# A change to a kernel

A Trainium2 kernel in Tile. Each change is traced through the code before it is run; then its result is given, and at the end why.

## The inputs

From the reference program:

~~~python
kernel_name = 'mk_conv_preact_d2_conv_nchw768_32eb48'
~~~

The reference program's inputs, by name, type and shape:

~~~text
x: float32 [2, 768, 64, 64]
L0_conv_in_proj_w: float32 [1536, 768]
L0_conv_conv_w: float32 [1536, 1, 3, 3]
L0_conv_conv_b: float32 [1536]
L0_conv_x_proj_w: float32 [56, 1536]
L0_conv_dt_w: float32 [1, 1536, 48]
L0_conv_dt_b: float32 [1, 1536]
L0_conv_A_log: float32 [1, 1536, 4]
L0_conv_D_param: float32 [1, 1536]
L0_conv_ln_g: float32 [1536]
L0_conv_ln_b: float32 [1536]
L0_conv_out_proj_w: float32 [768, 1536]
L1_conv_W_qkv: float32 [768, 768]
L1_conv_W_out: float32 [768, 768]
L1_conv_temp: float32 [12, 1]
~~~

## The kernel

This version passes the check below. Parts that the changes do not touch are left out, as marked.

~~~python
from contextlib import ExitStack
import concourse.bass as bass
import concourse.tile as tile
from concourse import mybir
from concourse._compat import with_exitstack
F32 = mybir.dt.float32
AF = mybir.ActivationFunctionType
ALU = mybir.AluOpType
AX = mybir.AxisListType
PSUM = bass.MemoryType.PSUM
DRAM = bass.MemoryType.DRAM
P = 128
NB, DM, H, W = 2, 768, 64, 64
L = H * W
DI = 2 * DM
R = DM // 16
NS = 4
RX = R + 2 * NS
KM = DM // P
KI = DI // P
G = 32
GC = DM // G
HEADS = 12
HD = DM // HEADS
EPS = 1e-5
TR = 8
TL = TR * W
NT = H // TR
NI = NB * NT
NQ0 = NI * KI
QL = 512
NQ = L // QL
NB4 = QL // P
PC_W, PC_A, PC_D, PC_CB, PC_DB, PC_G, PC_B, PC_N = 0, 9, 13, 14, 15, 16, 17, 18
EXPLN_SET = "natural_log_exp_and_others"
SILU_SET = "silu_and_others"
SOFTPLUS_SET = "softplus"
DMA_TAPS = (0, 2)
PE_TAPS = (1,)
AHEAD = 15
BEHIND = 12
N_SLOT = AHEAD + BEHIND + 9 + 9 + 2
N_MORE = 29
N_TAIL = BEHIND + 3 + AHEAD + 2
XD2 = 64
XM = XD2 + R
def group_norm_stats(nc, pool, ps_tile, mv, gavg, gsel, mean, rstd):
    def group_average(src, dst):
        pg = ps_tile("pg")
        for k in range(KM):
            nc.tensor.matmul(pg[:G, 0:1], gavg[:, k, :], src[:, k : k + 1], start=(k == 0), stop=(k == KM - 1))
        gs = pool.tile([G, 1], F32, tag="gn_g", name="gs")
        nc.vector.tensor_copy(gs, pg[:G, 0:1])
        pb = ps_tile("pb")
        for k in range(KM):
            nc.tensor.matmul(pb[:, k : k + 1], gsel[:, k, :], gs, start=True, stop=True)
        nc.vector.tensor_copy(dst, pb[:, :KM])
    cm = pool.tile([P, KM], F32, tag="gn_cm", name="cm")
    nc.vector.tensor_copy(cm, mv[:, :, 0])
    group_average(cm, mean)
    d = pool.tile([P, KM], F32, tag="gn_d", name="d")
    nc.vector.tensor_sub(d, cm, mean)
    nc.vector.tensor_mul(d, d, d)
    nc.vector.tensor_add(d, d, mv[:, :, 1])
    var = pool.tile([P, KM], F32, tag="gn_var", name="var")
    group_average(d, var)
    nc.vector.tensor_scalar_add(var, var, EPS)
    sd = pool.tile([P, KM], F32, tag="gn_sd", name="sd")
    nc.scalar.activation(sd, var, AF.Sqrt)
    nc.vector.reciprocal(rstd, sd)
@with_exitstack
def both_layers(
    ctx, tc, nc, consts, x, in_wP, xp_wP, dt_wP, out_wT, pc_in, comb_in, pick_in, xsum_in, gavg_in, gsel_in, wo_dr, bc_dr, x1, stats1,
    qkvP, woutP, temp_c, hcol_in, hsel_in, esel_in, out
):
    ident, ones, eps_c = consts
    wp = ctx.enter_context(tc.tile_pool(name="l0w", bufs=1))
    right = ExitStack()
    r0 = right.enter_context(tc.tile_pool(name="l0r", bufs=1, side="right"))
    pc = wp.tile([P, KI, PC_N], F32, name="pc")
    nc.sync.dma_start(pc, pc_in)
    comb = wp.tile([P, 2, P], F32, name="comb")
    nc.sync.dma_start(comb, comb_in)
    xsum = r0.tile([P, XM], F32, name="xsum")
    nc.sync.dma_start(xsum, xsum_in)
    pick = wp.tile([2, P + 1], F32, name="pick")
    nc.sync.dma_start(pick, pick_in)
    xp_w = r0.tile([P, KI, XD2], F32, name="xp_w")
    dt_w = r0.tile([XM, KI // 2, P], F32, name="dt_w")
    neg_a = r0.tile([P, KI, NS], F32, name="neg_a")
    bias_o = wp.tile([P, KM], F32, name="bias_o")
    xscale = [wp.tile([P, KM], F32, name=f"xscale{b}") for b in range(NB)]
    xbias = [wp.tile([P, KM], F32, name=f"xbias{b}") for b in range(NB)]
    xv = [x[b].rearrange("(k p) h w -> p k (h w)", p=P) for b in range(NB)]
    gp = ctx.enter_context(tc.tile_pool(name="l0gn", bufs=1))
    st_in = [gp.tile([P, KM, L // 512, 6], F32, name="st_in")] * NB
    mv_in = [gp.tile([P, KM, 2], F32, name=f"mv_in{b}") for b in range(NB)]
    xs_bufs = [r0.tile([P, TR + 2, W + 2], F32, name=f"xs{j}") for j in range(2)]
    carry = [r0.tile([P, 2, W], F32, name=f"carry{c}") for c in range(KI)]
    state = [r0.tile([P, NS], F32, name=f"state{c}") for c in range(KI)]
    zeros = r0.tile([P, W + 2], F32, name="zeros")
    nc.gpsimd.memset(zeros, 0.0)
    for xs in xs_bufs:
        nc.gpsimd.memset(xs, 0.0)
    for c in range(KI):
        nc.gpsimd.memset(carry[c][:, 0, :], 0.0)
    xd = r0.tile([XM, TL], F32, name="xd")
    rs = wp.tile([P, TL], F32, name="rs")
    slots = [wp.tile([P, TL], F32, name=f"u{j}") for j in range(N_SLOT)]
    def take():
        return slots.pop(0)
    give = slots.append
    wst = ctx.enter_context(tc.tile_pool(name="l0s", bufs=5))
    wk = ctx.enter_context(tc.tile_pool(name="l0wk", bufs=2))
    psA = ctx.enter_context(tc.tile_pool(name="l0_psa", bufs=1, space=PSUM))
    psC = ctx.enter_context(tc.tile_pool(name="l0_psc", bufs=1, space=PSUM))
    psZ = ctx.enter_context(tc.tile_pool(name="l0_psz", bufs=1, space=PSUM))
    psX = ctx.enter_context(tc.tile_pool(name="l0_psx", bufs=1, space=PSUM))
    psO = ctx.enter_context(tc.tile_pool(name="l0_pso", bufs=1, space=PSUM))
    psS = ctx.enter_context(tc.tile_pool(name="l0_pss", bufs=1, space=PSUM))
    acc = psC.tile([P, 512], F32, tag="acc", name="acc_mark")
    nc.tensor.matmul(acc, ident, xs_bufs[0][:, :TR, :W], start=True, stop=True)
    pieces = {}
    def gn_load(b, v):
        k, h = divmod(v, L // 512)
        if b == 0:
            pieces[b, v] = take()
        else:
            tag, bufs = (("delta", 3), ("sq", 3), ("du", 2))[v % 8 // 3]
            pieces[b, v] = wk.tile([P, 512], F32, tag=tag, name=f"xg{b}_{v}", bufs=bufs)
        nc.sync.dma_start(pieces[b, v], xv[b][:, k, h * 512 : (h + 1) * 512])
    def gn_piece(b, v):
        k, h = divmod(v, L // 512)
        piece = pieces.pop((b, v))
        nc.vector.bn_stats(st_in[b][:, k, h, :], piece)
        if b == 0:
            give(piece)
    def gn_finish(b):
        for k in range(KM):
            nc.vector.bn_aggr(mv_in[b][:, k, :], st_in[b][:, k, :, :])
        gavg = wst.tile([P, KM, G], F32, tag="w", name=f"gavg{b}")
        nc.sync.dma_start(gavg, gavg_in)
        gsel = wst.tile([G, KM, P], F32, tag="w", name=f"gsel{b}")
        nc.sync.dma_start(gsel, gsel_in)
        mean = gp.tile([P, KM], F32, name=f"xmean{b}")
        group_norm_stats(
            nc, gp, lambda name: psZ.tile([P, 512], F32, tag="pz", name=f"{name}{b}"), mv_in[b], gavg, gsel, mean, xscale[b]
        )
        nc.vector.tensor_scalar_mul(stats1[b][:, :, 2 * NT], mv_in[b][:, :, 0], -1.0)
        nc.vector.tensor_mul(xbias[b], mean, xscale[b])
        nc.vector.tensor_scalar_mul(xbias[b], xbias[b], -1.0)
    HM = DM // 2
    def out_weights_load(sp):
        wg = sp.tile([P, KI, DM], F32, name="wg")
        for k in range(0, KI, 3):
            nc.sync.dma_start(wg[:, k : k + 3, :], out_wT[k * P : (k + 3) * P, :].rearrange("(k p) m -> p k m", p=P))
        return wg
    def out_weights(sp, wg):
        gb = psO.tile([P, 2, 512], F32, tag="po", name="pgb")
        for e in range(2):
            for k in range(KI):
                nc.tensor.matmul(
                    gb[:2, e, :HM], pc[:, k, PC_G : PC_B + 1], wg[:, k, e * HM : (e + 1) * HM], start=(k == 0), stop=(k == KI - 1)
                )
        rows = sp.tile([2, 2, HM], F32, name="gb_rows")
        nc.scalar.copy(rows, gb[:2, :, :HM])
        rv = rows.rearrange("r e m -> r (e m)")
        pb = psS.tile([P, 512], F32, tag="st", name="pbo")
        for m in range(KM):
            nc.tensor.matmul(pb[:, m : m + 1], rv[:, m * P : (m + 1) * P], pick[:, P : P + 1], start=True, stop=True)
        nc.scalar.copy(bias_o, pb[:, :KM])
        wm = psO.tile([P, 2, 512], F32, tag="po", name="pwm")
        for e in range(2):
            nc.tensor.matmul(wm[:, e, :HM], pick[:, :P], rows[:, e, :], start=True, stop=True)
        wmean = sp.tile([P, 2, HM], F32, name="wmean")
# ... lines 176 to 179 left out
    def out_weights_store(wg, k):
        nc.sync.dma_start(
            wo_dr[:, k // 3, :, k % 3, :].rearrange("q p m -> p q m"), wg[:, k, :].rearrange("p (q m) -> p q m", m=2 * P)
        )
    us, deltas, dus, sqs, tms = {}, {}, {}, {}, {}
    xts, x0s, wis, wos, pas, accs, dgs, pxs, pzs, sts, pos, xrs = {}, {}, {}, {}, {}, {}, {}, {}, {}, {}, {}, {}
    def where(n):
        i, c = divmod(n, KI)
        return i, c, i // NT, i % NT
    def load_x(i, k):
        b, t = divmod(i, NT)
        xt = take()
        n = min(TL, L - W - t * TL)
        nc.sync.dma_start(xt[:, :n], xv[b][:, k, W + t * TL : W + t * TL + n])
        if n < TL and b + 1 < NB:
            nc.sync.dma_start(xt[:, n:], xv[b + 1][:, k, : TL - n])
        xts[i, k] = xt
    def norm_x(i, k):
        b, t = divmod(i, NT)
        n = min(TL, L - W - t * TL)
        for bb, c in ((b, slice(0, n)), (b + 1, slice(n, TL))):
            if bb < NB and c.start < TL:
                nc.scalar.activation(
                    xts[i, k][:, c], xts[i, k][:, c], AF.Identity, bias=xbias[bb][:, k : k + 1], scale=xscale[bb][:, k : k + 1]
                )
    def load_wi(n):
        w = wst.tile([P, KM, P], F32, tag="w", name=f"wi{n}")
        nc.sync.dma_start(w, in_wP[n % KI])
        wis[n] = w
    def load_wo(g):
        r = g % KI
        w = wst.tile([P, 3, 2 * P], F32, tag="w", name=f"wo{g}")
        nc.sync.dma_start(w, wo_dr[r // 4, r % 4])
        wos[g] = w
    def row0(n):
        if n == 0:
            x0s["tile"] = take()
            x0s[0] = x0s["tile"][:, : KM * W].rearrange("p (k w) -> p k w", w=W)
            nc.sync.dma_start(x0s[0], xv[0][:, :, :W])
            for k in range(KM):
                nc.scalar.activation(
                    x0s[0][:, k, :], x0s[0][:, k, :], AF.Identity, bias=xbias[0][:, k : k + 1], scale=xscale[0][:, k : k + 1]
                )
        p0 = psZ.tile([P, 512], F32, tag="pz", name=f"pa0_{n}")
        for k in range(KM):
            nc.tensor.matmul(p0[:, :W], wis[n][:, k, :], x0s[0][:, k, :], start=(k == 0), stop=(k == KM - 1))
        nc.scalar.copy(carry[n][:, 1, :], p0[:, :W])
        if n == KI - 1:
            give(x0s.pop("tile"))
    def in_proj(n):
        i, c, b, t = where(n)
        nn = TL if t < NT - 1 or b + 1 < NB else TL - W
        w = wis.pop(n)
        pa = psA.tile([P, 512], F32, tag="psa", name=f"pa{n}")
        for k in range(KM):
            nc.tensor.matmul(pa[:, :nn], w[:, k, :], xts[i, k][:, :nn], start=(k == 0), stop=(k == KM - 1))
        pas[n] = pa
        if c == KI - 1:
            for k in range(KM):
                give(xts.pop((i, k)))
    def in_proj_evict(n):
        i, c, b, t = where(n)
        pa = pas.pop(n)
        xs = xs_bufs[n % 2]
        nr = TR if t < NT - 1 else TR - 1
        nc.scalar.copy(xs[:, 0:2, 1 : W + 1], carry[c])
        nc.scalar.copy(xs[:, 2 : 2 + nr, 1 : W + 1], pa[:, : nr * W].rearrange("p (h w) -> p h w", w=W))
        if t < NT - 1:
            nc.scalar.copy(carry[c], pa[:, (TR - 2) * W :].rearrange("p (h w) -> p h w", w=W))
        else:
            nc.scalar.copy(xs[:, TR + 1, :], zeros)
            if b + 1 < NB:
                nc.scalar.copy(carry[c][:, 0, :], zeros[:, :W])
                nc.scalar.copy(carry[c][:, 1, :], pa[:, (TR - 1) * W :])
    def dma_taps(a):
        return DMA_TAPS if a >= AHEAD else ()
    def diag(a):
        c = a % KI
        dg = wk.tile([P, len(PE_TAPS), P], F32, tag="dg", name=f"dg{a}")
        for q, j in enumerate(PE_TAPS):
            nc.scalar.activation(dg[:, q, :], ident, AF.Copy, scale=pc[:, c, PC_W + j : PC_W + j + 1])
        dgs[a] = dg
    def tap_act(a):
        acc = psC.tile([P, 512], F32, tag="acc", name=f"acc{a}")
        nc.scalar.activation(
            acc.rearrange("p (h w) -> p h w", w=W), xs_bufs[a % 2][:, 1 : 1 + TR, 1 : 1 + W], AF.Copy,
            scale=pc[:, a % KI, PC_W + 4 : PC_W + 5],
        )
        accs[a] = acc
    def taps_act(a):
        xs, c = xs_bufs[a % 2], a % KI
        tms[a] = (tm_bufs[a % 2], tm_bufs[2])
        for tm, j in zip(tms[a], DMA_TAPS):
            dy, dx = divmod(j, 3)
            nc.scalar.activation(
                tm.rearrange("p (h w) -> p h w", w=W), xs[:, dy : dy + TR, dx : dx + W], AF.Copy,
                scale=pc[:, c, PC_W + j : PC_W + j + 1],
            )
    def taps_dma_sum(a):
        nc.gpsimd.dma_start(*tms[a], accum_op=ALU.add)
    def taps_dma(a):
        nc.gpsimd.dma_start(us[a], tms.pop(a)[0], accum_op=ALU.add)
    def taps_pe(a):
        xs, dg = xs_bufs[a % 2], dgs.pop(a)
        for q, j in enumerate(PE_TAPS):
            dy, dx = divmod(j, 3)
            nc.tensor.matmul(
                accs[a], dg[:, q, :], xs[:, dy : dy + TR, dx : dx + W], start=False, stop=(q == len(PE_TAPS) - 1),
                skip_group_check=True,
            )
    def taps_dve(a):
        c = a % KI
        taps = [j for j in range(9) if j != 4 and j not in PE_TAPS + dma_taps(a)]
        xs, acc = xs_bufs[a % 2], accs.pop(a).rearrange("p (h w) -> p h w", w=W)
        u = take()
        us[a] = u
        for j in taps:
            dy, dx = divmod(j, 3)
            dst = u.rearrange("p (h w) -> p h w", w=W) if j == taps[-1] else acc
            nc.vector.scalar_tensor_tensor(
                dst, xs[:, dy : dy + TR, dx : dx + W], pc[:, c, PC_W + j : PC_W + j + 1], acc, ALU.mult, ALU.add
            )
    def silu(a):
        nc.scalar.activation(us[a], us[a], AF.Silu, bias=pc[:, a % KI, PC_CB : PC_CB + 1])
    def x_proj_pair(a):
        i, c, b, t = where(a)
        if c == 0:
            pxs[i] = psX.tile([P, 512], F32, tag="px", name=f"px{i}")
        for e in range(2):
            nc.tensor.matmul(
                pxs[i][e * XD2 : (e + 1) * XD2, :], xp_w[:, c + e, :], us[a + e], start=(c == 0), stop=(c == KI - 2)
            )
    def x_halves(i):
        xe = wk.tile([P, TL], F32, tag="o", name=f"xe{i}", bufs=1)
        nc.scalar.copy(xe, pxs.pop(i))
        pxs["halves"] = xe
    def x_sum(i):
        px = psX.tile([P, 512], F32, tag="px", name=f"pxs{i}")
        nc.tensor.matmul(px[:XM, :], xsum, pxs.pop("halves"), start=True, stop=True)
        pxs["sum"] = px
    def x_dbl(i):
        nc.scalar.copy(xd, pxs.pop("sum")[:XM, :])
        nc.sync.dma_start(bc_dr[i], xd[R : R + 2 * NS, :])
    def load_bc(i, h):
        nc.sync.dma_start(bc[:, h * NS : (h + 1) * NS, :], bc_dr[i][h * NS : (h + 1) * NS, :].partition_broadcast(P))
    def dt_pair(g):
        pz = psZ.tile([P, 2, 512], F32, tag="pz", name=f"pz{g}")
        for e in range(2):
            r = slice(e * XD2, e * XD2 + R)
            nc.tensor.matmul(pz[:, e, :], dt_w[r, (g % KI) // 2, :], xd[r, :], start=True, stop=True)
        pzs[g] = pz
    def softplus_pair(g):
        pz = pzs.pop(g)
        for e in range(2):
            deltas[g + e] = wk.tile([P, TL], F32, tag="delta", name=f"dl{g + e}", bufs=3)
            nc.scalar.activation(deltas[g + e], pz[:, e, :], AF.Softplus, bias=pc[:, (g + e) % KI, PC_DB : PC_DB + 1])
    def exps(g):
        c = g % KI
        for n in range(NS):
            nc.scalar.activation(das[g % 2][:, n, 1:], deltas[g], AF.Exp, scale=neg_a[:, c, n : n + 1])
    def du(g):
        dus[g] = wk.tile([P, TL], F32, tag="du", name=f"du{g}")
        nc.gpsimd.tensor_mul(dus[g], deltas.pop(g), us[g])
    def sum1(g):
        da = das[g % 2]
        nc.gpsimd.tensor_add(da[:, 0:2, 1:], da[:, 0:2, 1:], da[:, 2:4, 1:])
    def sum2(g):
        da = das[g % 2]
        nc.gpsimd.tensor_add(ysum, da[:, 0, 1:], da[:, 1, 1:])
    def d_times_u(g):
        nc.scalar.activation(us[g], us[g], AF.Copy, scale=pc[:, g % KI, PC_D : PC_D + 1])
    def y_dma(g):
        nc.gpsimd.dma_start(us[g], ysum, accum_op=ALU.add)
    def scan(g):
        i, c, b, t = where(g)
        nc.vector.tensor_mul(s[:, :, 1:], dus.pop(g).unsqueeze(1).to_broadcast([P, NS, TL]), bc[:, :NS, :])
        sf = s.rearrange("p n l -> p (n l)")
        nc.vector.tensor_tensor_scan(sf, das[g % 2].rearrange("p n l -> p (n l)"), sf, 0.0, ALU.mult, ALU.add)
    def state_in(g):
        i, c, b, t = where(g)
        nc.scalar.copy(s[:, :, 0], state[c] if t else zeros[:, :NS])
    def times_c(g):
        nc.vector.tensor_mul(das[g % 2][:, :, 1:], s[:, :, 1:], bc[:, NS:, :])
    def state_out(g):
        i, c, b, t = where(g)
        if t < NT - 1:
            nc.scalar.copy(state[c], s[:, :, TL])
    def square(g):
        sqs[g] = wk.tile([P, TL], F32, tag="sq", name=f"sq{g}", bufs=3)
        nc.scalar.activation(sqs[g], us[g], AF.Square)
    def sums_pair(g):
        i, c, b, t = where(g)
        if c == 0:
            sts[i] = psS.tile([P, 512], F32, tag="st", name=f"st{i}")
        st = sts[i]
        for j in range(4):
            e = j % 2
            src = us[g + e] if j < 2 else sqs.pop(g + e)
            nc.tensor.matmul(st[32 * j : 32 * (j + 1), :], ones[:, :32], src, start=(c == 0), stop=(c == KI - 2))
    def norm_sums(i):
        pt = wk.tile([P, TL], F32, tag="sq", name=f"pt{i}", bufs=3)
        nc.scalar.copy(pt, sts.pop(i))
        sqs["pt"] = pt
    def norm_rs(i):
        pt = sqs.pop("pt")
        pm = psZ.tile([P, 2, 512], F32, tag="pz", name=f"pm{i}")
        for e in range(2):
            nc.tensor.matmul(pm[:, e, :], comb[:, e, :], pt, start=True, stop=True)
        mu2 = wk.tile([P, TL], F32, tag="sq", name=f"mu2_{i}", bufs=3)
        nc.scalar.activation(mu2, pm[:, 0, :], AF.Square)
        return pm, mu2
    def norm_rs2(i, pm, mu2):
        nc.vector.scalar_tensor_tensor(mu2, mu2, -1.0, pm[:, 1, :], ALU.mult, ALU.add)
        nc.vector.tensor_scalar_max(mu2, mu2, 0.0)
        nc.scalar.activation(rs, mu2, AF.Ln, bias=eps_c)
        nc.scalar.activation(rs, rs, AF.Exp, scale=-0.5)
    def load_xr(g):
        i, r = (g - BEHIND) // KI, g % KI
        b, t = divmod(i, NT)
        for e in range(2):
            m = 2 * (r // 4) + e
            xr = take()
            nc.sync.dma_start(xr, xv[b][:, m, t * TL : (t + 1) * TL])
            xrs[i, m] = xr
    def out_proj(g):
        i, r = (g - BEHIND) // KI, g % KI
        w = wos.pop(g)
        if r % 4 == 0:
            pos[0] = psO.tile([P, 2, 512], F32, tag="po", name=f"po{g}")
        po = pos[0]
        for kk in range(3):
            k = 3 * (r % 4) + kk
            for e in range(2):
                nc.tensor.matmul(
                    po[:, e, :], w[:, kk, e * P : (e + 1) * P], us[i * KI + k], start=(k == 0), stop=(k == KI - 1)
                )
            if r // 4 == 2:
                give(us.pop(i * KI + k))
    def out_evict(g):
        po = pos[0]
        i, r = (g - 1 - BEHIND) // KI, (g - 1) % KI
        b, t = divmod(i, NT)
        for e in range(2):
            m = 2 * (r // 4) + e
            xr = xrs[i, m]
            nc.vector.tensor_mul(po[:, e, :], po[:, e, :], rs)
            nc.vector.scalar_tensor_tensor(xr, po[:, e, :], bias_o[:, m : m + 1], xr, ALU.add, ALU.add)
            nc.sync.dma_start(x1[b][m * P : (m + 1) * P, t * TL : (t + 1) * TL], xr)
    def out_sums(g):
        i, r = (g - 3 - BEHIND) // KI, (g - 3) % KI
        b, t = divmod(i, NT)
        for e in range(2):
            m = 2 * (r // 4) + e
            xr = xrs.pop((i, m))
            junk = wk.tile([P, TL], F32, tag="o", name=f"jk{g}_{e}", bufs=1)
            for q, f in enumerate((AF.Identity, AF.Square)):
                nc.scalar.activation(
                    junk, xr, f, bias=stats1[b][:, m, 2 * NT : 2 * NT + 1], accum_out=stats1[b][:, m, q * NT + t : q * NT + t + 1]
                )
            give(xr)
    scale1 = [gp.tile([P, KM], F32, name=f"scale1_{b}") for b in range(NB)]
    bias1 = [gp.tile([P, KM], F32, name=f"bias1_{b}") for b in range(NB)]
    ss = [gp.tile([P, KM, NQ], F32, name=f"ss{b}") for b in range(NB)]
    x1s, w1s, pis, pits, ats, dots, phs = {}, {}, {}, {}, {}, {}, {}
    def gn_next(b):
        mv = gp.tile([P, KM, 2], F32, name=f"mv1_{b}")
        for q in range(2):
            nc.vector.tensor_reduce(mv[:, :, q], stats1[b][:, :, q * NT : (q + 1) * NT], AX.X, ALU.add)
        nc.vector.tensor_scalar_mul(mv, mv, 1.0 / L)
        sq = gp.tile([P, KM], F32, name=f"msq{b}")
        nc.vector.tensor_mul(sq, mv[:, :, 0], mv[:, :, 0])
        nc.vector.tensor_sub(mv[:, :, 1], mv[:, :, 1], sq)
        nc.vector.tensor_scalar_max(mv[:, :, 1], mv[:, :, 1], 0.0)
        nc.vector.tensor_sub(mv[:, :, 0], mv[:, :, 0], stats1[b][:, :, 2 * NT])
        gavg = wst.tile([P, KM, G], F32, tag="w", name=f"gavg1_{b}")
        nc.sync.dma_start(gavg, gavg_in)
        gsel = wst.tile([G, KM, P], F32, tag="w", name=f"gsel1_{b}")
        nc.sync.dma_start(gsel, gsel_in)
        mean = gp.tile([P, KM], F32, name=f"mean1_{b}")
        group_norm_stats(
            nc, gp, lambda name: psZ.tile([P, 512], F32, tag="pz", name=f"{name}1_{b}"), mv, gavg, gsel, mean, scale1[b]
        )
        nc.vector.tensor_mul(bias1[b], mean, scale1[b])
        nc.vector.tensor_scalar_mul(bias1[b], bias1[b], -1.0)
    def load_x1(b, j, k):
        x1s[b, j, k] = take()
        nc.sync.dma_start(x1s[b, j, k], x1[b][k * P : (k + 1) * P, j * QL : (j + 1) * QL])
    def norm_x1(b, j, k):
        nc.scalar.activation(
            x1s[b, j, k], x1s[b, j, k], AF.Identity, bias=bias1[b][:, k : k + 1], scale=scale1[b][:, k : k + 1]
        )
    def load_w1(name, src):
        w = wst.tile([P, KM, P], F32, tag="w", name=name)
        nc.sync.dma_start(w, src)
        return w
    def p1_mm(d, w, pa, ks):
        b, j, m = d
        for k in ks:
            nc.tensor.matmul(pa, w[:, k, :], x1s[b, j, k], start=(k == 0), stop=(k == KM - 1))
        if m == KM - 1 and ks[-1] == KM - 1:
            for k in range(KM):
                give(x1s.pop((b, j, k)))
    def p1_evict(d, pa):
        b, j, m = d
        w = take()
        nc.scalar.copy(w, pa)
        junk = wk.tile([P, TL], F32, tag="o", name=f"jk1_{b}_{j}_{m}", bufs=1)
        nc.scalar.activation(junk, w, AF.Square, accum_out=ss[b][:, m, j : j + 1])
        w1s[b, m, j] = w
    def p3_load(d):
        b, j, m = d
        xr = take()
        nc.sync.dma_start(xr, x1[b][m * P : (m + 1) * P, j * QL : (j + 1) * QL])
        return load_w1(f"wo1_{b}_{j}_{m}", woutP[m]), xr
    def p3_scale(d, w):
        nc.gpsimd.tensor_mul(w, w, ats[d[0]].unsqueeze(2).to_broadcast([P, KM, P]))
    def p3_mm(d, w, po, ks):
        b, j, m = d
        for k in ks:
            nc.tensor.matmul(po, w[:, k, :], w1s[b, k, j], start=(k == 0), stop=(k == KM - 1))
        if m == KM - 1 and ks[-1] == KM - 1:
            for k in range(KM):
                give(w1s.pop((b, k, j)))
    def p3_evict(d, po, xr):
        b, j, m = d
        nc.vector.tensor_add(xr, po, xr)
        nc.sync.dma_start(out[b][m * P : (m + 1) * P, j * QL : (j + 1) * QL], xr)
        give(xr)
    TILES1 = [(b, j) for b in range(NB) for j in range(NQ)]
    P1 = [("p1", (b, j, m)) for b, j in TILES1 for m in range(KM)]
    P3 = [[("p3", (b, j, m)) for j in range(NQ) for m in range(KM)] for b in range(NB)]
    n1 = KM * NQ
# ... lines 512 to 514 left out
    order += P1[n1 + 42 :] + P3[0][KM + 30 :] + P3[1]
    ready, scaled, cur = {}, set(), {"p": 0}
    def next_x1(d):
        at = TILES1.index(d[:2]) + 1
        return [TILES1[at] + (k,) for k in range(d[2] + 1)] if at < len(TILES1) else []
    def half_a():
        p = cur["p"]
        kind, d = order[p]
        for q in range(p, min(p + 4, len(order))):
            if q not in ready:
                kq, dq = order[q]
                ready[q] = (load_w1(f"wq{q}", qkvP[dq[2]]),) if kq == "p1" else p3_load(dq)
        for q in range(p, min(p + 3, len(order))):
            if order[q][0] == "p3" and q not in scaled and order[q][1][0] in ats:
                p3_scale(order[q][1], ready[q][0])
                scaled.add(q)
        if kind == "p1":
            cur["new"] = [t for t in next_x1(d) if t not in x1s]
            for t in cur["new"]:
                load_x1(*t)
        bank, tag = ((psA, "psa"), (psC, "acc"))[p % 2]
        cur["ps"] = bank.tile([P, 512], F32, tag=tag, name=f"mm{p}")
        (p1_mm if kind == "p1" else p3_mm)(d, ready[p][0], cur["ps"], range(3))
    def half_b():
        p = cur["p"]
        kind, d = order[p]
        (p1_mm if kind == "p1" else p3_mm)(d, ready[p][0], cur["ps"], range(3, KM))
        if kind == "p1":
            p1_evict(d, cur["ps"])
            for t in cur["new"]:
                norm_x1(*t)
        else:
            p3_evict(d, cur["ps"], ready[p][1])
        ready[p] = None
        cur["p"] += 1
    def product(n=1):
        for _ in range(n):
            half_a()
            half_b()
    def squares(b, j):
        for m in range(KM):
            w2 = take()
            nc.scalar.activation(w2, w1s[b, m, j], AF.Square)
            sqs[b, j, m] = w2
    def head_weights(b):
        nrm = gp.tile([P, KM], F32, name=f"nrm{b}")
        nc.vector.tensor_reduce(nrm, ss[b], AX.X, ALU.add)
        nc.vector.tensor_scalar_max(nrm, nrm, 1e-24)
        nc.vector.reciprocal(nrm, nrm)
        nc.vector.tensor_mul(nrm, nrm, temp)
        nc.vector.tensor_mul(gcol, hcol, nrm.unsqueeze(2).to_broadcast([P, KM, 32]))
    def head_rows(b, j):
        pr = psX.tile([P, 512], F32, tag="px", name=f"pr{b}_{j}")
        for m in range(KM):
            w2 = sqs.pop((b, j, m))
            r = 32 * (m % 4)
            nc.tensor.matmul(pr[r : r + 32, :], gcol[:, m, :], w2, start=(m < 4), stop=(m in (2, 3, 4, 5)))
            give(w2)
        lt = wk.tile([P, QL], F32, tag="du", name=f"lt{b}_{j}", bufs=2)
        nc.scalar.copy(lt, pr)
        pits["lt"] = lt
    def head_columns(b, j):
        pl = psX.tile([P, 512], F32, tag="px", name=f"pl{b}_{j}")
        plv = pl[:, : NB4 * HEADS].rearrange("p (q h) -> p q h", h=HEADS)
        lt = pits.pop("lt")
        for q in range(NB4):
            nc.tensor.matmul(plv[:, q, :], lt[:, q * P : (q + 1) * P], hsel, start=True, stop=True)
        pis["l"] = plv
    def softmax_a(b, j):
        plv = pis.pop("l")
        mx = small.tile([P, NB4], F32, tag="mx", name=f"mx{b}_{j}")
        nc.vector.tensor_reduce(mx, plv, AX.X, ALU.max)
        e = small.tile([P, NB4, HEADS], F32, tag="e", name=f"e{b}_{j}")
        nc.vector.tensor_sub(e, plv, mx.unsqueeze(2).to_broadcast([P, NB4, HEADS]))
        nc.scalar.activation(e, e, AF.Exp)
        pis["e"] = e
    def softmax_b(b, j):
        e = pis.pop("e")
        sm = small.tile([P, NB4], F32, tag="sm", name=f"sm{b}_{j}")
# ... lines 594 to 599 left out
        pt = psS.tile([P, 512], F32, tag="st", name=f"pt{b}_{j}")
# ... lines 601 to 604 left out
        pit = wk.tile([P, QL], F32, tag="delta", name=f"pit{b}_{j}", bufs=3)
        nc.scalar.copy(pit, pt)
        pits[b, j] = pit
    def spread(b, j, ms):
        for m in ms:
            if m in (0, 4):
                pits["z"] = psZ.tile([P, 2, 512], F32, tag="pz", name=f"ppz{b}_{j}_{m}")
            if m == 2:
                pits["o"] = psO.tile([P, 2, 512], F32, tag="po", name=f"ppo{b}_{j}")
            pb = pits["o" if m in (2, 3) else "z"][:, m % 2, :]
            r = 32 * (m % 4)
            nc.tensor.matmul(pb, esel[r : r + HEADS, m, :], pits[b, j][r : r + HEADS, :], start=True, stop=True)
            pits[b, j, m] = pb
    def times_pi(b, j, ms):
        for m in ms:
            w, v = w1s[b, m, j], take()
            nc.vector.tensor_mul(v, pits.pop((b, j, m)), w)
            w1s[b, m, j] = v
            pis[b, j, m] = w
    def pi_sums(b, j, ms):
        for m in ms:
            w = pis.pop((b, j, m))
            nc.vector.tensor_tensor_reduce(w, w1s[b, m, j], w, 1.0, 0.0, ALU.mult, ALU.add, dots[b][:, m, j : j + 1])
            give(w)
    def attention(b, lead, more):
        dots[b] = gp1.tile([P, KM, NQ], F32, name=f"dots{b}")
        phs[b] = gp1.tile([P, NQ, HEADS], F32, name=f"ph{b}")
# ... lines 632 to 659 left out
        ph = gp1.tile([P, HEADS], F32, name=f"phs{b}")
        nc.vector.tensor_reduce(ph, phs[b].rearrange("p j h -> p h j"), AX.X, ALU.add)
        product()
        pp = psS.tile([P, 512], F32, tag="st", name=f"pp{b}")
        nc.tensor.matmul(pp[:, :HEADS], ones, ph, start=True, stop=True)
        ppv = pp[:, :HEADS].rearrange("p (m e) -> p m e", e=2)
        rp = gp1.tile([P, KM], F32, name=f"rp{b}")
# ... lines 667 to 670 left out
        at = gp1.tile([P, KM], F32, name=f"at{b}")
# ... lines 672 to 678 left out
    N_PIECE = KM * (L // 512)
    PER_STEP = 3
    with tc.manual_schedule():
# ... lines 682 to 694 left out
        def step(g, prep=None):
            a, n = g + AHEAD, g + AHEAD + 2
            v = n
            do_b, do_c = 0 <= g < NQ0, BEHIND <= g < NQ0 + BEHIND
            if n + 1 < NQ0:
                load_wi(n + 1)
            elif NQ0 <= n + 1 < NQ0 + N_TAIL:
                wis[n + 1] = load_w1(f"wq_{n}", qkvP[(n + 1) % KM])
            if BEHIND <= g + 1 < NQ0 + BEHIND:
                load_wo(g + 1)
            if do_c and g % 4 == 3:
                load_xr(g)
            if n < KI:
                row0(n)
            for q in range(v * PER_STEP, min((v + 1) * PER_STEP, N_PIECE)):
                gn_load(1, q)
            xd_now = g % KI == KI - 2 and 0 <= g // KI + 1 < NI
            if xd_now:
                x_halves(g // KI + 1)
            if g % 2 == 1 and 0 <= g + 1 < NQ0:
                dt_pair(g + 1)
            if n < NQ0:
                in_proj(n)
            elif n < NQ0 + N_TAIL:
                pas[n] = psA.tile([P, 512], F32, tag="psa", name=f"pq{n}")
                p1_mm(P1[n - NQ0][1], wis.pop(n), pas[n], range(KM))
            if g % 2 == 0 and 0 <= g - 4 < NQ0:
                sums_pair(g - 4)
            if xd_now:
                x_sum(g // KI + 1)
            if BEHIND < g <= NQ0 + BEHIND and (g - BEHIND) % 4 == 0:
                out_evict(g)
            if 0 <= a < NQ0:
                taps_dve(a)
            for q in range((v - 1) * PER_STEP, min(v * PER_STEP, N_PIECE)):
                if q >= 0:
                    gn_piece(1, q)
            if BEHIND + 2 < g and (g - BEHIND) % 4 == 2:
                out_sums(g)
            if 0 <= a + 1 < NQ0:
                diag(a + 1)
            do_silu = g % 4 == 1 and 0 < a <= NQ0
            do_soft = g % 2 == 1 and 0 <= g + 1 < NQ0
            if do_silu:
                nc.scalar.preload_act_table_set(SILU_SET)
# ... lines 740 to 750 left out
            if n < NQ0:
                in_proj_evict(n)
                i, c, b, t = where(n)
                if i + 1 < NI:
                    for k in {6: [0], 7: [1], 8: [2], 11: [3, 4, 5]}.get(c, []):
                        load_x(i + 1, k)
                    for k in {8: [0], 9: [1], 10: [2], 11: [3, 4, 5]}.get(c, []):
                        norm_x(i + 1, k)
                else:
                    for k in {6: [0], 7: [1], 8: [2], 11: [3, 4, 5]}.get(c, []):
                        load_x1(0, 0, k)
# ... lines 762 to 769 left out
                    norm_x1(0, d[1] + 1, k)
            if AHEAD <= a + 1 < NQ0:
                taps_act(a + 1)
            if 0 <= g - 2 < NQ0:
                square(g - 2)
            if g % KI == 2 and BEHIND < g < NQ0 + BEHIND:
                norm_sums(g // KI - 1)
            rs_now = g % KI == 3 and BEHIND < g < NQ0 + BEHIND
            if rs_now:
                pm, mu2 = norm_rs(g // KI - 1)
            if 0 <= g - 1 < NQ0:
                sum1(g - 1)
            if do_b:
                du(g)
            if 0 <= g - 1 < NQ0:
                sum2(g - 1)
                y_dma(g - 1)
            if AHEAD <= a < NQ0:
                taps_dma(a)
            if AHEAD <= a + 1 < NQ0:
                taps_dma_sum(a + 1)
            if do_b:
                scan(g)
                if g % KI == KI - 1 and g + 1 < NQ0:
                    load_bc(g // KI + 1, 0)
            if rs_now:
                norm_rs2(g // KI - 1, pm, mu2)
            if do_b:
                d_times_u(g)
            if g == -1:
# ... lines 800 to 805 left out
            if do_b:
                times_c(g)
                if g % KI == KI - 1 and g + 1 < NQ0:
                    load_bc(g // KI + 1, 1)
            if 0 <= g + 1 < NQ0:
                state_in(g + 1)
            if do_c:
                out_proj(g)
            if 0 <= a + 1 < NQ0:
                taps_pe(a + 1)
            if prep:
                prep()
# ... lines 818 to 824 left out
        with tc.tile_pool(name="l0st", bufs=1, side="right") as sp:
            wg = out_weights_load(sp)
            for g in range(-AHEAD - 2, -1):
                step(g, (lambda: out_weights(sp, wg)) if g == -AHEAD + 5 else None)
                if g >= -AHEAD + 7:
                    for k in ((g + AHEAD - 7) * 2, (g + AHEAD - 7) * 2 + 1):
                        if k < KI:
                            out_weights_store(wg, k)
        late = right.enter_context(tc.tile_pool(name="l0l", bufs=1, side="right"))
        bc = late.tile([P, 2 * NS, TL], F32, name="bc")
        ysum = late.tile([P, TL], F32, name="ysum")
        tm_bufs = [late.tile([P, TL], F32, name=f"tm{j}") for j in range(3)]
        das = [late.tile([P, NS, TL + 1], F32, name=f"da{j}") for j in range(2)]
        for da in das:
            nc.gpsimd.memset(da[:, :, 0], 0.0)
        s = late.tile([P, NS, TL + 1], F32, name="s")
        for g in range(-1, NQ0 + 1):
            step(g)
        right.close()
        gp1 = ctx.enter_context(tc.tile_pool(name="l1c", bufs=1, side="right"))
        small = ctx.enter_context(tc.tile_pool(name="l1k", bufs=2, side="right"))
        slots += [gp1.tile([P, TL], F32, name=f"v{j}") for j in range(N_MORE)]
        temp = gp1.tile([P, KM], F32, name="temp")
        nc.sync.dma_start(temp, temp_c)
        hcol = gp1.tile([P, KM, 32], F32, name="hcol")
        nc.sync.dma_start(hcol, hcol_in)
        gcol = gp1.tile([P, KM, 32], F32, name="gcol")
        hsel = gp1.tile([P, HEADS], F32, name="hsel")
        nc.sync.dma_start(hsel, hsel_in)
        esel = gp1.tile([P, KM, P], F32, name="esel")
        nc.sync.dma_start(esel, esel_in)
        pi4 = [gp1.tile([P, NB4, 4, 32], F32, name=f"pi4_{j}") for j in range(2)]
        for pi in pi4:
            nc.gpsimd.memset(pi, 0.0)
        for g in range(NQ0 + 1, NQ0 + BEHIND + 3):
            step(g)
        product(2)
        gn_next(1)
# ... lines 863 to 868 left out
def mamba_then_attention(
    ctx, tc, x, in_wP, xp_wP, dt_wP, out_wT, pc_in, comb_in, pick_in, xsum_in, qkvP, woutP, temp_c, ident_in, gavg_in, gsel_in, hcol_in, hsel_in, esel_in, out
):
    nc = tc.nc
    keep = ctx.enter_context(tc.tile_pool(name="keep", bufs=1))
    dram = ctx.enter_context(tc.tile_pool(name="dram", bufs=1, space=DRAM))
    x1 = [dram.tile([DM, L], F32, name=f"x1_{b}") for b in range(NB)]
    stats1 = [keep.tile([P, KM, 2 * NT + 1], F32, name=f"stats1_{b}") for b in range(NB)]
    ident = keep.tile([P, P], F32, name="ident")
    nc.sync.dma_start(ident, ident_in)
    ones = keep.tile([P, P], F32, name="ones")
    nc.vector.memset(ones, 1.0)
    eps_c = keep.tile([P, 1], F32, name="eps_c")
    nc.vector.memset(eps_c, EPS)
    consts = (ident, ones, eps_c)
    wo_dr = dram.tile([KM // 2, KI // 3, P, 3, 2 * P], F32, name="wo_dr")
    bc_dr = [dram.tile([2 * NS, TL], F32, name=f"bc_dr{i}") for i in range(NI)]
# ... lines 886 to 889 left out
def kernel(**inputs):
# ... lines 891 to 894 left out
    def rows(v, n):
        return v.reshape(KI, P, n).transpose(1, 0, 2)
# ... lines 897 to 911 left out
    gavg = np.zeros((DM, G), np.float32)
    gavg[ch, ch // GC] = 1.0 / GC
    gsel = np.zeros((G, DM), np.float32)
# ... lines 915 to 930 left out
    def by_chunk(w):
        return w.T.reshape(KM, P, -1, P).transpose(2, 1, 0, 3)
# ... lines 933 to 936 left out
    xsum = np.zeros((P, XM), np.float32)
# ... lines 938 to 966 left out
    args = {
        k: nc.dram_tensor(k, v.shape, mybir.dt.from_np(v.dtype), kind="ExternalInput").ap() for k, v in arrays.items()
    }
    out = nc.dram_tensor("out", (NB, DM, H, W), F32, kind="ExternalOutput").ap()
# ... lines 971 to 975 left out
~~~

## The check

Each version is built for the chip and then run in the instruction-level simulator with its race detector on. The run must end, and the outputs must be finite and agree with the reference within bounds. A version can fail by a data race, a semaphore race, a deadlock, NaN or inf, wrong values, a read of memory that it has not written, or a refusal by the build. The simulator fills memory that was never written with NaN and refuses most reads of bytes that still belong to an earlier tile. Tile gives a tile its slot at its first write; tiles of one tag take their slots in the order in which the code first writes them, while other ready work may be reordered; a deadlock over slots is found when the kernel is built.

## Change 1, to the kernel above

~~~diff
--- before.py
+++ after.py
@@ -110,7 +110,7 @@
     def take():
         return slots.pop(0)
     give = slots.append
-    wst = ctx.enter_context(tc.tile_pool(name="l0s", bufs=5))
+    wst = ctx.enter_context(tc.tile_pool(name="l0s", bufs=4))
     wk = ctx.enter_context(tc.tile_pool(name="l0wk", bufs=2))
     psA = ctx.enter_context(tc.tile_pool(name="l0_psa", bufs=1, space=PSUM))
     psC = ctx.enter_context(tc.tile_pool(name="l0_psc", bufs=1, space=PSUM))
@@ -310,12 +310,13 @@
                 pxs[i][e * XD2 : (e + 1) * XD2, :], xp_w[:, c + e, :], us[a + e], start=(c == 0), stop=(c == KI - 2)
             )
     def x_halves(i):
-        xe = wk.tile([P, TL], F32, tag="o", name=f"xe{i}", bufs=1)
+        xe = take()
         nc.scalar.copy(xe, pxs.pop(i))
         pxs["halves"] = xe
     def x_sum(i):
         px = psX.tile([P, 512], F32, tag="px", name=f"pxs{i}")
-        nc.tensor.matmul(px[:XM, :], xsum, pxs.pop("halves"), start=True, stop=True)
+        nc.tensor.matmul(px[:XM, :], xsum, pxs["halves"], start=True, stop=True)
+        give(pxs.pop("halves"))
         pxs["sum"] = px
     def x_dbl(i):
         nc.scalar.copy(xd, pxs.pop("sum")[:XM, :])
@@ -340,16 +341,15 @@
     def du(g):
         dus[g] = wk.tile([P, TL], F32, tag="du", name=f"du{g}")
         nc.gpsimd.tensor_mul(dus[g], deltas.pop(g), us[g])
+    def ysums(g, n):
+        return ysum[:, n * (1 + g % 2), :]
     def sum1(g):
         da = das[g % 2]
-        nc.gpsimd.tensor_add(da[:, 0:2, 1:], da[:, 0:2, 1:], da[:, 2:4, 1:])
-    def sum2(g):
-        da = das[g % 2]
-        nc.gpsimd.tensor_add(ysum, da[:, 0, 1:], da[:, 1, 1:])
+        nc.gpsimd.tensor_add(ysum[:, 0 : 2 + g % 2 : 1 + g % 2, :], da[:, 0:2, 1:], da[:, 2:4, 1:])
     def d_times_u(g):
         nc.scalar.activation(us[g], us[g], AF.Copy, scale=pc[:, g % KI, PC_D : PC_D + 1])
-    def y_dma(g):
-        nc.gpsimd.dma_start(us[g], ysum, accum_op=ALU.add)
+    def y_dma(g, n):
+        nc.gpsimd.dma_start(us[g], ysums(g, n), accum_op=ALU.add)
     def scan(g):
         i, c, b, t = where(g)
         nc.vector.tensor_mul(s[:, :, 1:], dus.pop(g).unsqueeze(1).to_broadcast([P, NS, TL]), bc[:, :NS, :])
@@ -431,7 +431,8 @@
         for e in range(2):
             m = 2 * (r // 4) + e
             xr = xrs.pop((i, m))
-            junk = wk.tile([P, TL], F32, tag="o", name=f"jk{g}_{e}", bufs=1)
+            junk = take()
+            give(junk)
             for q, f in enumerate((AF.Identity, AF.Square)):
                 nc.scalar.activation(
                     junk, xr, f, bias=stats1[b][:, m, 2 * NT : 2 * NT + 1], accum_out=stats1[b][:, m, q * NT + t : q * NT + t + 1]
@@ -483,8 +484,9 @@
         b, j, m = d
         w = take()
         nc.scalar.copy(w, pa)
-        junk = wk.tile([P, TL], F32, tag="o", name=f"jk1_{b}_{j}_{m}", bufs=1)
+        junk = take()
         nc.scalar.activation(junk, w, AF.Square, accum_out=ss[b][:, m, j : j + 1])
+        give(junk)
         w1s[b, m, j] = w
     def p3_load(d):
         b, j, m = d
@@ -718,14 +720,14 @@
             elif n < NQ0 + N_TAIL:
                 pas[n] = psA.tile([P, 512], F32, tag="psa", name=f"pq{n}")
                 p1_mm(P1[n - NQ0][1], wis.pop(n), pas[n], range(KM))
-            if g % 2 == 0 and 0 <= g - 4 < NQ0:
-                sums_pair(g - 4)
+            if g % 2 == 1 and 0 <= g - 5 < NQ0:
+                sums_pair(g - 5)
             if xd_now:
                 x_sum(g // KI + 1)
+            if 0 <= a < NQ0:
+                taps_dve(a)
             if BEHIND < g <= NQ0 + BEHIND and (g - BEHIND) % 4 == 0:
                 out_evict(g)
-            if 0 <= a < NQ0:
-                taps_dve(a)
             for q in range((v - 1) * PER_STEP, min(v * PER_STEP, N_PIECE)):
                 if q >= 0:
                     gn_piece(1, q)
@@ -770,20 +772,19 @@
                     norm_x1(0, d[1] + 1, k)
             if AHEAD <= a + 1 < NQ0:
                 taps_act(a + 1)
-            if 0 <= g - 2 < NQ0:
-                square(g - 2)
-            if g % KI == 2 and BEHIND < g < NQ0 + BEHIND:
-                norm_sums(g // KI - 1)
+            if 0 <= g - 3 < NQ0:
+                square(g - 3)
             rs_now = g % KI == 3 and BEHIND < g < NQ0 + BEHIND
             if rs_now:
-                pm, mu2 = norm_rs(g // KI - 1)
+                norm_sums(g // KI - 1)
             if 0 <= g - 1 < NQ0:
                 sum1(g - 1)
             if do_b:
                 du(g)
             if 0 <= g - 1 < NQ0:
-                sum2(g - 1)
-                y_dma(g - 1)
+                y_dma(g - 1, 0)
+            if 0 <= g - 2 < NQ0:
+                y_dma(g - 2, 1)
             if AHEAD <= a < NQ0:
                 taps_dma(a)
             if AHEAD <= a + 1 < NQ0:
@@ -792,8 +793,6 @@
                 scan(g)
                 if g % KI == KI - 1 and g + 1 < NQ0:
                     load_bc(g // KI + 1, 0)
-            if rs_now:
-                norm_rs2(g // KI - 1, pm, mu2)
             if do_b:
                 d_times_u(g)
             if g == -1:
@@ -811,6 +810,8 @@
                 state_in(g + 1)
             if do_c:
                 out_proj(g)
+            if rs_now:
+                norm_rs2(g // KI - 1, *norm_rs(g // KI - 1))
             if 0 <= a + 1 < NQ0:
                 taps_pe(a + 1)
             if prep:
@@ -832,13 +833,13 @@
                             out_weights_store(wg, k)
         late = right.enter_context(tc.tile_pool(name="l0l", bufs=1, side="right"))
         bc = late.tile([P, 2 * NS, TL], F32, name="bc")
-        ysum = late.tile([P, TL], F32, name="ysum")
+        ysum = late.tile([P, 3, TL], F32, name="ysum")
         tm_bufs = [late.tile([P, TL], F32, name=f"tm{j}") for j in range(3)]
         das = [late.tile([P, NS, TL + 1], F32, name=f"da{j}") for j in range(2)]
         for da in das:
             nc.gpsimd.memset(da[:, :, 0], 0.0)
         s = late.tile([P, NS, TL + 1], F32, name="s")
-        for g in range(-1, NQ0 + 1):
+        for g in range(-1, NQ0 + 2):
             step(g)
         right.close()
         gp1 = ctx.enter_context(tc.tile_pool(name="l1c", bufs=1, side="right"))
@@ -856,7 +857,7 @@
         pi4 = [gp1.tile([P, NB4, 4, 32], F32, name=f"pi4_{j}") for j in range(2)]
         for pi in pi4:
             nc.gpsimd.memset(pi, 0.0)
-        for g in range(NQ0 + 1, NQ0 + BEHIND + 3):
+        for g in range(NQ0 + 2, NQ0 + BEHIND + 3):
             step(g)
         product(2)
         gn_next(1)
~~~

### Trace

1. Hunks in order:
- `wst` goes from `bufs=5` to `bufs=4`: tag "w", 3072 B per partition per slot (6·128·4).
- `x_halves`/`x_sum`: `xe` becomes a `take()` slot, given back after the matmul.
- `sum1` writes two planes of a three-plane `ysum`; `sum2` goes; `y_dma(g, n)` runs twice per g.
- `out_sums` and `p1_evict`: `junk` becomes a slot; tag "o" is gone.
- `sums_pair(g - 5)` runs on odd g; `taps_dve` precedes `out_evict`; `square(g - 3)`; `norm_sums` moves to g%12 == 3; `norm_rs` and `norm_rs2` follow `out_proj`.
- `ysum` becomes `[P, 3, TL]`; the loop boundary moves by one step, to `NQ0 + 2`.

2. `ysum` planes. For even g the slice is `0:2:1`, planes 0 and 1; for odd g it is `0:3:2`, planes 0 and 2. `ysums(g, n)` gives `n * (1 + g % 2)`: 0 and 1, or 0 and 2. Both agree. At step 5, `sum1(4)` writes 0 and 1, `y_dma(4, 0)` reads 0, and `y_dma(3, 1)` reads 2, written at step 4. At step 6, `sum1(5)` writes 0 and 2, after both reads in program order, so the tile's dependency tracking supplies the waits. First trip: step 1 runs `sum1(0)` and `y_dma(0, 0)`; step 2 runs `y_dma(0, 1)`. Last trip: `y_dma(191, 1)` at g = 193, inside `range(-1, NQ0 + 2)` and before `right.close()`. Every read plane has been written.

3. Are two accumulating DMAs into `us[g]` ordered? The Trainium skill's DMA page warns that an accumulate may lose another write to the same bytes unless the earlier DMA's semaphore is waited on. Both name the same tile `us[g]`, a step apart, so the second follows a tracked write of that tile and gets a wait. `d_times_u(g)` at step g precedes both; `square(g)` at step g+3 follows both.

4. Sums and squares. At odd g, `sums_pair(g - 5)` needs squares g-5 and g-4, written at steps g-2 and g-1. At g = 15, pair 10 closes the group (`c == KI - 2`), and `norm_sums(0)` reads `st` later in that step; the next `c == 0` is at g = 17. Tag "sq" at g = 15 holds square 12, `pt` and `mu2`: three of three. `pt` and `mu2` are done within the step, so square 13 at g = 16 has room. For the last tile, pair 190 is at g = 195 and `norm_sums(15)` is in the same step.

5. Does `rs` arrive in time? `norm_rs2` at g = 15 follows `out_proj(15)`; `out_evict` first runs at g = 16, then 20 and 24, and `rs` is rewritten at 27. `out_proj(15)` reads `us` 9..11; `y_dma(11, 1)` was at g = 13. "po" is evicted at 16 before `out_proj(16)` allocates it again. These orders hold.

6. Slot list. N_SLOT = 15+12+9+9+2 = 47. At g = 12i+20, before release, `us` holds 36, `xts` 6 and `xrs` 2: 44. `x_halves` falls at g%12 == 10, when six `us` are already released (about 32 left), so it fits. In the tail at g = 176: 36 `us`, 6 `x1s`, 2 `xrs`, and two `w` if each step evicts one product, so 46; `junk` makes 47. Further `x1s` loads lie in left-out lines of `step`, so the margin here cannot be settled. The early `give(junk)` in `out_sums` only puts the tile at the back of the list, and its next writer is ordered after it.

7. Space. "o" frees 2048 B and a "w" slot frees 3072 B; `ysum` adds 4096 B. The total falls.

8. Tag "w" with four slots, ordinary steps. `load_wi(n + 1)` and `load_wo(g + 1)` come before `in_proj(n)` and `out_proj(g)`. Live: wi(n), wi(n+1), wo(g), wo(g+1), four in all. It fits exactly. The calls of `gn_finish` sit in left-out lines.

9. Tag "w" in the products. `half_a` loads `range(p, min(p + 4, len(order)))`, that is p..p+3, then multiplies with p. Four live; fits. The last step is g = NQ0+14, n = NQ0+31; `n + 1 < NQ0 + N_TAIL` is 32 < 32, so no `wis` tile is left over. The last `wo` is also consumed by then (`g + 1 < NQ0 + BEHIND`).

10. What is live at `product(2)` followed by `gn_next(1)`? Product 0 loads q0..q3 and consumes q0; product 1 loads q4 and consumes q1. Live afterwards: q2, q3, q4, loaded but not yet multiplied, whether they are p1 or p3 items (each takes one "w" tile). `gn_next(1)` then creates `gavg` with tag "w", the fourth slot, and `gsel` with tag "w", a fifth tile. With `bufs=5` this was an exact fit; now there are four slots.

11. Can `gavg` be freed for `gsel`? `group_norm_stats` calls `group_average(cm, mean)` and then `group_average(d, var)`. Each runs matmuls on `gavg` and then `gsel`. The second use of `gavg` depends on `mean`, which comes from `gsel` matmuls. So `gavg` cannot be released before `gsel` is loaded. Any earlier copy of these tiles does not help: the live set is already q2, q3, q4, gavg.

12. Can q2 be freed instead? Its only readers are the matmuls of product 2, written after `gn_next(1)`. All this sits inside `with tc.manual_schedule():`, whose name and the hand interleaving point to engine order as written. TensorE then meets the `gsel` matmul first, which waits for the `gsel` DMA, which waits for a slot, which waits for product 2 behind it on TensorE. That is a cycle. If the scheduler could bring product 2 forward, it would not be one: product 2 is P1 item 34 or so of batch 0, independent of `gn_next(1)`. The printed code gives no sign of that under a manual schedule.

13. Remaining places. `pz` use by the moved `norm_rs` follows the step's softplus work as far as printed. `acc` and `psa` usage is unchanged. The stepped `ysum` slice is a plain SBUF free-dimension step, legal for the Pool add. `x_sum`'s give after its matmul is before any later taker in program order.

14. Weighing: the data flow of the retimed sums holds. The cut of "w" to four slots meets five tiles needed together at `gn_next(1)` after `product(2)`, on printed lines. The tight slot list in the tail is a lesser, unsettled risk. The forecast is a slot deadlock found when the kernel is built.

Verdict before the run: it deadlocks (chance of passing: 14 in 100).

### Result

The version deadlocked.

~~~text
DeadlockException: Deadlock detected!
Tile gsel1_1_13978 (needed by I-13979, InstDMACopy from kernel.py::458) is waiting for a slot of tag 'w' of pool 'l0s' (bufs=4); all of that tag's slots are held by gavg1_1_13976, wq2_13935, wq3_13937, wq4_13954.
If the tiles on a line above must be live at the same time, raise bufs= for their tag or give some of them another tag.
  line 972, in kernel: with tile.TileContext(nc) as tc:
~~~

## Trying a fix

Steps 10 to 12 found this fault. Tag 'w' of pool 'l0s' has four slots, held by gavg1_1, wq2, wq3 and wq4, while gsel1_1 needs a fifth at line 458. A repair must move one tile off the tag; gavg fits a "du" slot.

~~~diff
--- before.py
+++ after.py
@@ -453,5 +453,5 @@
         nc.vector.tensor_scalar_max(mv[:, :, 1], mv[:, :, 1], 0.0)
         nc.vector.tensor_sub(mv[:, :, 0], mv[:, :, 0], stats1[b][:, :, 2 * NT])
-        gavg = wst.tile([P, KM, G], F32, tag="w", name=f"gavg1_{b}")
+        gavg = wk.tile([P, KM, G], F32, tag="du", name=f"gavg1_{b}")
         nc.sync.dma_start(gavg, gavg_in)
         gsel = wst.tile([G, KM, P], F32, tag="w", name=f"gsel1_{b}")
~~~

After product(2), wq2, wq3, wq4 and gsel1_1 fill the four slots, and the next weight waits only for gsel's earlier matmuls. gavg needs 768 B of a 2048 B "du" slot, so no space is added. Printed steps keep at most one "du" tile live between du and scan, which leaves the second for gavg. Left-out calls and a fault hidden behind the deadlock, such as a race in the retimed sums, remain the risk. Chance of passing: 86 in 100.

The patched version passed the check.

The passing run confirms that moving `gavg` to "du" cures the deadlock for the check; the patched version was not run on a chip. The steady loop keeps four weight slots. What is given up is a little freedom: a later tile of tag "du", such as `lt` in `head_rows`, may wait for `gavg`. The try says that a repair must move one tile off the tag, which is too strict: the message also offers a larger `bufs=`, at the price of the slot that the change saved. `gn_finish` still creates both constants under tag "w"; its callers are left out, and the run shows no fault there. No run tested the retimed sums alone.

## Why change 1 failed

The deciding rule, that tiles live together need a slot each, is in the message. No holder can leave: the readers of the prefetched weights are written after `gn_next(1)`, and the second averaging in `group_norm_stats` reads `gavg` after a result that needs `gsel`. The earlier `bufs=5` fitted exactly and protected these lines.

On a chip. The build stops while the instructions are being ordered, so no program exists and nothing reaches a chip.

The trace in hindsight. Step 10 decided the case with its count, and step 11 rightly showed why `gavg` stays held. Step 12 rested on a guess that `manual_schedule` keeps the written order; the result bears that out for this case.

Steps 6, 8 and 13 leaned in part on left-out lines. Step 6's doubt, the 47-slot list in the tail, is not what the message reports. The patched version leaves `N_SLOT`, the `xe` and `junk` takes and the retimed sums of steps 2 to 5 as the change wrote them, and it passes, which speaks against a fault there.

To carry over. When a change lowers `bufs` on a tag, count the live tiles at every user of that tag, including a rare one such as the group-norm constants created while prefetched weights are still unread, and not only in the steady loop.
